# A change to a kernel

A Trainium2 kernel in raw Bass. Each change is traced through the code before it is run; then its result is given, and at the end why.

## The inputs

The reference program's inputs, by name, type and shape:

~~~text
x: float32 [16, 128, 128]
ctx_1024: float32 [16, 128, 128]
L0_xattn_Wq: float32 [16, 128, 64]
L0_xattn_Wk: float32 [16, 128, 64]
L0_xattn_Wv: float32 [16, 128, 64]
L0_xattn_Wo: float32 [1024, 128]
L0_ffn_w_gate: float32 [352, 128]
L0_ffn_w_up: float32 [352, 128]
L0_ffn_w_down: float32 [128, 352]
L1_xattn_Wq: float32 [128, 1024]
L1_xattn_Wk: float32 [128, 1024]
L1_xattn_Wv: float32 [128, 1024]
L1_xattn_Wk_ip: float32 [128, 1024]
L1_xattn_Wv_ip: float32 [128, 1024]
L1_xattn_Wo: float32 [1024, 128]
L1_xattn_bo: float32 [128]
L1_ffn_rw1: float32 [128, 512]
L1_ffn_rb1: float32 [512]
L1_ffn_rw2: float32 [512, 8]
L1_ffn_rb2: float32 [8]
L1_ffn_w1: float32 [8, 128, 512]
L1_ffn_b1: float32 [8, 512]
L1_ffn_w2: float32 [8, 512, 128]
L1_ffn_b2: float32 [8, 128]
~~~

## The kernel

This version passes the check below. Parts that the changes do not touch are left out, as marked.

~~~python
import math
from contextlib import ExitStack
import concourse.bass as bass
from concourse import mybir
ALU = mybir.AluOpType
ACT = mybir.ActivationFunctionType
AX_X = mybir.AxisListType.X
F32 = mybir.dt.float32
F32R = mybir.dt.float32r
I32 = mybir.dt.int32
U32 = mybir.dt.uint32
P = 128
B, S, D = 16, 128, 128
H, HD = 16, 64
INNER = H * HD
PAIR = 2
GROUPS = B // PAIR
HB = 4
BLOCKS = H // HB
STEPS = BLOCKS * 2
TILES = HB * HD // P
TEXT = 77
# ... lines 23 to 25 left out
E, HID, TOPK = 8, 512, 2
KT_HID = HID // P
QUAD = 4
QUADS = B // QUAD
# ... lines 30 to 41 left out
NT = TOPK * B * S // P + E - 1
PARTS = [(0, PAIR), (PAIR, PAIR), (QUAD, QUAD), (2 * QUAD, QUAD), (3 * QUAD, QUAD)]
UNITS = [(0, QUAD), (QUAD, QUAD), (2 * QUAD, QUAD), (3 * QUAD, PAIR), (3 * QUAD + PAIR, PAIR)]
EARLY_U = 3
EARLY_ROWS = TOPK * UNITS[EARLY_U][0] * S
NT_EARLY = -((E * (P - 1) - EARLY_ROWS) // P)
SPARE = E - 1
RW_GROUPS = GROUPS // 2
ROW = D + 1
# ... lines 51 to 56 stand in the diff
    keep = ExitStack()
    def sem(name):
        return keep.enter_context(nc.semaphore(name))
# ... lines 60 to 63 left out
    with keep:
        x_sb = sbuf("x_sb", [P, B, D])
# ... lines 66 to 107 left out
        xn_sb = [sbuf(f"xn_sb{i}", [P, QUAD, D], F32, mem) for i in range(2)]
# ... lines 109 to 114 left out
        ysum = sbuf("ysum", [P, B, TOPK, D])
# ... lines 116 to 157 left out
        gate_p = sbuf("gate_p", [P, 4, B])
# ... lines 159 to 184 left out
        scores = [sbuf(f"scores{i}", [P, HB, S], F32, mem) for i in range(4)]
# ... lines 186 to 190 left out
        neg_max = sbuf("neg_max", [P, 4, 2, HB], F32, mem)
        sums = sbuf("sums", [P, 4, 2, HB], F32, mem)
# ... lines 193 to 195 left out
        ps_scores = psum_banks(["ps_s0", "ps_s1"], mem)
# ... lines 197 to 208 left out
        py = psum_banks(["py0", "py1"], mem)
# ... lines 210 to 237 left out
        s_y = [sem(f"y_loaded{q}") for q in range(QUADS)]
        class Chain:
# ... lines 240 to 246 left out
            def link(self, ins):
                ins.then_inc(self.sem, 1)
                self.n = self.n + 1
                self.eng.wait_ge(self.sem, self.n)
        def wait_pos(eng, s, n):
            if not isinstance(n, int) or n > 0:
                eng.wait_ge(s, n)
# ... lines 254 to 260 stand in the diff
               "v_ready", "q_copied", "k_copied", "v_copied", "ctx_staged", "max_ready", "sum_ready",
               "w_quant", "wT_ready", "w_hi", "w_lo", "centerA", "msA", "rstdA", "xq", "tA", "hiA", "loA", "gate",
               "tanh", "gate_read", "up", "h", "hq", "hT", "hT_copied", "down", "x_ffn", "centerC", "msC", "rstdC", "xnC",
               "tC", "hiC", "loC", "centerD", "msD", "rstdD", "xnD", "tD", "hiD", "loD")}
        NG = 2 * GROUPS
        SEGS = [[(0, S)], [(0, TEXT), (TEXT, S)]]
# ... lines 267 to 275 left out
        FFN_FROM, FFN_TO = 2 * STEPS, (NG - 1) * STEPS - 4
        D_AT = [(81, 83, 84, 85), (91, 93, 94, 95), (101, 103, 104, 105), (106, 107, 108, 109), (111, 112, 113, 114),
                (116, 117, 118, 119), (124, 125, 126, 127), (NG * STEPS + 4,)]
        BIAS_AT = 98
        ROUTE_FROM = (114, 117, 120, NG * STEPS)
        LIST_AT = ROUTE_FROM[EARLY_U - 1] + 4
        TAIL = NG * STEPS + 2
        def d_at(N):
            for d, at in enumerate(D_AT):
                if N in at:
                    return {"s": 4 + at.index(N), "d": d}
            return {"s": None, "d": None}
        def routes(N):
            return [(u, N - at) for u, at in enumerate(ROUTE_FROM) if 0 <= N - at <= 4]
# ... lines 290 to 299 left out
        def trunk(eng, step):
            def at(G, s):
                N = G * STEPS + s
                step(G, G % GROUPS, s, G // GROUPS, 1 if G > GROUPS else 0, first=G == 0, last=G == NG - 1,
                     nxt=1 if G >= GROUPS - 1 else 0, f=ffn_at(N), fd=d_at(N))
            for N in range(TAIL):
                G = min(N // STEPS, NG - 1)
                at(G, N - G * STEPS)
            return lambda N: at(NG - 1, N - (NG - 1) * STEPS)
# ... lines 309 to 332 left out
        def quad(q):
            return slice(q * QUAD, (q + 1) * QUAD)
# ... lines 335 to 368 left out
        def part_high(act, p):
            act.wait_ge(s_ctxp, p + 1)
            nc.scalar.activation(ctx_view(ctxT_hi, p), ctx_psum(p), ACT.Copy).then_inc(s_ctx_hi, 1)
            act.wait_ge(NS["xnT"], p + 1)
            nc.scalar.activation(xnT_hi[:, span(p), :], xn_psum(p), ACT.Copy).then_inc(NS["hi"], 1)
        def w0_high(act, j):
            i, cols = w0_half(j)
            act.wait_ge(s_w0[j], 16)
            nc.scalar.activation(l0_hi[:, i, cols], w_raw[i][:, cols], ACT.Copy).then_inc(s_split0_hi, 1)
# ... lines 378 to 385 left out
        def statistics(dve, p):
            b0, nb = PARTS[p]
            dve.wait_ge(s_x[p], 16)
            for b in range(b0, b0 + nb):
                ins = nc.vector.bn_stats(stats[:, b, :], x_sb[:, b, :])
            ins.then_inc(norm_chain, 1)
            dve.wait_ge(norm_chain, 2 * p + 1)
            for b in range(b0, b0 + nb):
                ins = nc.vector.bn_aggr(mean_var[:, b, :], stats[:, b, :])
            ins.then_inc(norm_chain, 1)
            dve.wait_ge(norm_chain, 2 * p + 2)
            nc.vector.tensor_scalar(rstd[:, span(p)], mean_var[:, span(p), 1], EPS, None,
                                    ALU.add).then_inc(NS["stats"], 1)
        def normalise(dve, p):
            b0, nb = PARTS[p]
            dve.wait_ge(NS["rstd"], p + 1)
            for b in range(b0, b0 + nb):
                ins = nc.vector.tensor_scalar(xn_sb[p % 2][:, b - b0, :], x_sb[:, b, :], mean_var[:, b, 0:1],
# ... lines 404 to 417 left out
        def setup_vector(dve):
            statistics(dve, 0)
            normalise(dve, 0)
            w0_low(dve, 0)
            part_low(dve, 0)
# ... lines 423 to 428 stand in the diff
            b0, nb = PARTS[p]
            wait_pos(pool, NS["xnT"], p - 1)
            nc.gpsimd.tensor_tensor(xn_sb[p % 2][:, 0:nb, :], x_sb[:, span(p), :],
                                    over_width(mean_var[:, span(p), 0], nb), ALU.subtract).then_inc(NS["centred"], 1)
        def scale_part(pool, p):
            b0, nb = PARTS[p]
            pool.wait_ge(NS["rstd"], p + 1)
            pool.wait_ge(NS["centred"], p)
            nc.gpsimd.tensor_tensor(xn_sb[p % 2][:, 0:nb, :], xn_sb[p % 2][:, 0:nb, :],
                                    over_width(rstd[:, span(p)], nb), ALU.mult).then_inc(NS["xn"], 1)
        def rstd_part(pool, p):
            pool.wait_ge(NS["stats"], p + 1)
            nc.gpsimd.tensor_tensor(rstd[:, span(p)], rstd[:, span(p)], minus_half[:, span(p)],
                                    ALU.pow).then_inc(NS["rstd"], 1)
        def weights_transpose(pe, N):
            if N in WT_AT[:2]:
                i = WT_AT.index(N)
                pe.wait_ge(SS["w_quant"], i + 1)
                pe.wait_ge(s_ctx_lo if i else NS["lo"], len(PARTS))
                for t, (r0, rn) in enumerate(FT):
                    ins = nc.tensor.transpose(pf[i][:, r0:r0 + rn], fw_raw[0:rn, i, t, :], ident[0:rn, 0:rn])
                ins.then_inc(SS["wT_ready"], 1)
            if N == WT_AT[2]:
                pe.wait_ge(SS["w_quant"], 3)
                pe.wait_ge(SS["w_lo"], 1)
                for t, (r0, rn) in enumerate(FT):
                    ins = nc.tensor.transpose(pf[0][0:rn, t * P:(t + 1) * P], dw_raw[:, r0:r0 + rn], ident[:, :])
                ins.then_inc(SS["wT_ready"], 1)
        def weights_high(act, N):
            if N in WT_AT[:2]:
                i = WT_AT.index(N)
                act.wait_ge(SS["wT_ready"], i + 1)
                nc.scalar.activation(guT_hi[:, i, :], pf[i][:, 0:FF], ACT.Copy).then_inc(SS["w_hi"], 1)
            if N == WT_AT[2]:
                act.wait_ge(SS["wT_ready"], 3)
                for t, (r0, rn) in enumerate(FT):
                    ins = nc.scalar.activation(dnT[0:rn, t, :], pf[0][0:rn, t * P:(t + 1) * P], ACT.Copy)
                ins.then_inc(SS["w_hi"], 1)
        def weights_low(dve, N):
            if N in WT_LOW:
                i = WT_LOW.index(N)
# ... lines 470 to 472 left out
        def trunk_tensor(pe):
# ... lines 474 to 619 left out
            def ranks(u, with_totals):
# ... lines 621 to 635 left out
                if with_totals:
                    pe.wait_ge(MS["counted"], u + 1)
                    ins = nc.tensor.matmul(pf[1][:, QUAD * E:(QUAD + 1) * E], ones_pp[:, :], counts[:, u, :],
# ... lines 639 to 668 left out
            def step(G, g, s, lay, prev, first=False, last=False, nxt=None, f=None, fd=None):
# ... lines 670 to 673 left out
                if s < STEPS:
                    hb, par = s // 2, s % 2
                    m = G * BLOCKS + hb
                    if par == 0:
                        pe.wait_ge(SS["q_copied"], m + 1)
                        pe.wait_ge(SS["k_copied"], k_upto(m + 1))
                    if par == 0:
                        l2 = prev if s < 2 else lay
# ... lines 682 to 688 stand in the diff
                                for half in range(2):
                                    rows = slice(HD * half, HD * half + HD)
                                    ins = nc.tensor.matmul(ps_scores[half][:, j * S:(j + 1) * S],
                                                           QT[hb % 2][rows, t, bb, :], k_home(m)[rows, t, bb, :],
                                                           start=True, stop=True)
                                    if j == HB - 1:
# ... lines 695 to 697 left out
                if s < STEPS:
                    if par == 1:
                        project_v(m, G, hb, lay, last and hb == BLOCKS - 1)
                    elif hb + 1 < BLOCKS:
                        project_q(m + 1, g, hb + 1, lay)
                        project_k(m + 1, g, hb + 1, lay)
                    elif not last:
# ... lines 705 to 718 left out
                if (s >= 2 or not first) and s - 2 < STEPS:
                    pe.wait_ge(SS["probs_ready"], n - 1)
# ... lines 721 to 725 left out
                    for j in range(HB):
# ... lines 727 to 730 left out
                if s % 2 == 0 and (s >= 4 or not first) and s < STEPS + 4:
# ... lines 732 to 736 left out
                    for bb in range(PAIR):
                        for t in range(TILES):
                            for par in range(2):
                                i = t * 2 + par
                                ins = nc.tensor.matmul(
                                    ps_heads[par * HD:(par + 1) * HD, (bb * TILES + t) * S:(bb * TILES + t + 1) * S],
# ... lines 743 to 772 left out
        def trunk_scalar(act):
            def copy_q(m, hb):
                act.wait_ge(SS["q_ready"], m + 1)
                nc.scalar.activation(QT[hb % 2][:, :, :, :].rearrange("p t b s -> p (t b s)"),
                                     q_bank(m)[:, :], ACT.Copy,
                                     scale=float(HD) ** -0.5).then_inc(SS["q_copied"], 1)
            def copy_k(m, hb):
                if m < GROUPS * BLOCKS:
                    act.wait_ge(SS["k_ready"], m + 1)
                    nc.scalar.activation(KT[hb % 2][:, :, :, :],
                                         k_bank(m, 0)[:, :].rearrange("p (t s b) -> p t b s", t=TILES, b=PAIR),
                                         ACT.Copy).then_inc(SS["k_copied"], 1)
# ... lines 785 to 794 left out
            def mean_square(g, which, src, name):
                act.wait_ge(SS["center" + name], g + 1)
                wait_pos(act, SS["rstd" + name], 2 * g - 1)
                for b in range(PAIR):
                    ins = nc.scalar.activation(fsq[:, b, :], src[:, b, :], ACT.Square, scale=float(D) ** -0.5,
                                               accum_out=fms[:, which, b:b + 1])
                ins.then_inc(SS["ms" + name], 1)
            def high(g, bank, name):
                act.wait_ge(SS["t" + name], g + 1)
                nc.scalar.activation(xnT_hi[:, bass.ds(g * PAIR, PAIR), :],
                                     bank[:, 0:PAIR * S].rearrange("p (b s) -> p b s", b=PAIR),
                                     ACT.Copy).then_inc(SS["hi" + name], 1)
# ... lines 807 to 811 left out
            def slot(s, n, a, c):
                if s == 0 and a is not None:
                    act.wait_ge(SS["tA"], a + 1)
                    wait_pos(act, SS["up"], a)
                    nc.scalar.activation(fqT_hi[:, :, :].rearrange("p b s -> p (b s)"), pf[0][:, 0:PAIR * S],
                                         ACT.Copy).then_inc(SS["hiA"], 1)
                if s == 2 and c is not None:
                    for b in range(PAIR):
# ... lines 820 to 824 left out
                        nc.scalar.activation(hqT[0:FT[2][1], b, 2, :], pf[b][0:FT[2][1], 2 * S:3 * S],
                                             ACT.Copy).then_inc(SS["hT_copied"], 1)
                if s == 4 and a is not None:
                    act.wait_ge(SS["gate"], a + 1)
                    wait_pos(act, SS["h"], a)
                    for b in range(PAIR):
                        ins = nc.scalar.activation(silu_h[:, b, :], pf[b][:, 0:FF], ACT.Tanh, scale=0.5)
# ... lines 832 to 834 left out
            def router_half(u, k):
# ... lines 836 to 838 left out
                nc.scalar.activation(hidT[k][:, :, :].rearrange("p b s -> p (b s)"), pf[0][:, :], ACT.Identity,
                                     bias=rbT[:, 1, k:k + 1], scale=0.5).then_inc(MS["r_half"], 1)
# ... lines 841 to 844 left out
            def router_silu(u, k):
# ... lines 846 to 849 left out
                nc.scalar.activation(hidT[k][:, 0:nb, :].rearrange("p b s -> p (b s)"), pf[k % 2][:, 0:nb * S], ACT.Silu,
                                     bias=rbT[:, 0, k:k + 1]).then_inc(MS["r_silu"], 1)
# ... lines 852 to 865 left out
            def copy_heads(s, G, first):
                if (s >= 4 or not first) and s < STEPS + 4:
# ... lines 868 to 870 left out
                    nc.scalar.activation(headsT[:, :, :, :].rearrange("p b t s -> p (b t s)"),
                                         ps_heads[:, :], ACT.Copy).then_inc(SS["heads_copied"], 1)
            def copy_probs(n, s, G, first):
                if (s >= 2 or not first) and s - 2 < STEPS:
                    act.wait_ge(SS["pT_ready"], n - 1)
                    wait_pos(act, SS["heads_ready"], G * BLOCKS + (s - 6) // 2 + 1)
                    nc.scalar.activation(probsT[(s - 2) % 4][:, :, :].rearrange("p h s -> p (h s)"),
                                         ps_pT[:, :], ACT.Copy).then_inc(SS["pT_copied"], 1)
# ... lines 879 to 884 stand in the diff
                    if par == 0 and (hb + 1 < BLOCKS or not last):
                        copy_q(m + 1, (hb + 1) % BLOCKS)
                early_slot(**f)
                if fd["s"] == 6:
                    mean_square(fd["d"], 2, fz, "D")
# ... lines 890 to 896 stand in the diff
                    if par == 1:
                        act.wait_ge(SS["v_ready"], m + 1)
                        wait_pos(act, SS["heads_ready"], m - 1)
                        nc.scalar.activation(V[hb % 2][:, :, :].rearrange("p b d -> p (b d)"),
                                             v_bank(m)[:, :], ACT.Copy).then_inc(SS["v_copied"], 1)
                    if lay == 0:
                        act.wait_ge(SS["max_ready"], n + 1)
                        for j in range(HB):
# ... lines 905 to 912 stand in the diff
                for p, t in parts_at(n):
                    if t == 3:
                        part_high(act, p)
# ... lines 916 to 922 stand in the diff
                if fd["s"] == 7:
                    high(fd["d"], ps_pT, "D")
# ... lines 925 to 935 left out
        def trunk_vector(dve):
            chain = Chain(dve, "t_chain")
            def update_x(mr, g):
# ... lines 939 to 942 left out
                xs = x_sb[:, bass.ds(g * PAIR, PAIR), :]
                nc.vector.tensor_tensor(xs, ps_heads[:, 0:PAIR * D].rearrange("p (b d) -> p b d", b=PAIR), xs,
                                        ALU.add).then_inc(SS["x_updated"], 1)
            def over_keys(v, width):
                return v.rearrange("p (h a) -> p h a", a=1).broadcast_to([P, HB, width])
# ... lines 948 to 1009 left out
            def center(which, dst, xs, name):
                chain.need()
                nc.vector.scalar_tensor_tensor(out=dst[:, :, :], in0=bc_d(fmean[:, which, :]), scalar=-1.0 / D,
                                               in1=xs, op0=ALU.mult, op1=ALU.add).then_inc(SS["center" + name], 1)
# ... lines 1014 to 1028 left out
            def x_plus(c):
                if c is not None:
                    dve.wait_ge(SS["down"], c + 1)
                    nc.vector.tensor_tensor(x_of(c), pf[1][:, 0:PAIR * D].rearrange("p (b d) -> p b d", b=PAIR),
                                            x_of(c), ALU.add).then_inc(SS["x_ffn"], 1)
            def slot(s, part, n=None, a=None, c=None, d=None):
# ... lines 1035 to 1103 left out
                if a is not None:
                    if at == (4, 3):
                        dve.wait_ge(SS["tanh"], a + 1)
                        for b in range(PAIR):
                            ins = nc.vector.scalar_tensor_tensor(out=silu_h[:, b, :], in0=silu_h[:, b, :], scalar=1.0,
                                                                 in1=pf[b][:, 0:FF], op0=ALU.add, op1=ALU.mult)
# ... lines 1110 to 1125 left out
            def bank_of(par):
                return ps_scores[par][:, :].rearrange("p (h s) -> p h s", h=HB)
            def masked_scores(n, s):
                dve.wait_ge(SS["scores_ready"], n + 1)
                wait_pos(dve, SS["probs_ready"], n - 3)
                nc.vector.tensor_tensor(scores[s % 4][:, :, :], bank_of(s % 2),
                                        causal[:, :].rearrange("p (a s) -> p a s", a=1).broadcast_to([P, HB, S]),
                                        ALU.add).then_inc(SS["masked"], 1)
            def row_max(s, src, lay):
                for i, (k0, k1) in enumerate(SEGS[lay]):
                    ins = nc.vector.tensor_reduce(neg_max[:, s % 4, i, :], src[:, :, k0:k1], AX_X, ALU.max,
# ... lines 1137 to 1153 stand in the diff
                wait_pos(dve, SS["probs_ready"], n - 3)
                dve.wait_ge(SS["max_ready"], n + 1)
                for i, (k0, k1) in enumerate(SEGS[1]):
                    ins = nc.vector.tensor_tensor(scores[s % 4][:, :, k0:k1], bank_of(s % 2)[:, :, k0:k1],
                                                  over_keys(neg_max[:, s % 4, i, :], k1 - k0), ALU.add)
                ins.then_inc(SS["shifted"], 1)
            def step(G, g, s, lay, prev, first=False, last=False, nxt=None, f=None, fd=None):
                n = G * STEPS + s
                def part(i):
                    if i == 0:
                        weights_low(dve, n)
                    if i in (2, 3) and QUANT_FROM <= n < QUANT_TO:
                        now = [k for k in range(21) if QUANT_FROM + k * (QUANT_TO - QUANT_FROM) // 21 == n]
# ... lines 1167 to 1179 stand in the diff
                p4, before = (s - 1) % 4, prev if s == 0 else lay
                has_sums = (s >= 1 or not first) and s - 1 < STEPS
                if has_sums and s % 2 == 0:
                    exp_sums(n, p4, before)
# ... lines 1184 to 1188 left out
                if s < STEPS and s % 2 == 0:
                    if lay == 0:
                        masked_scores(n, s)
                        if has_sums:
                            invert_sums(n, p4, before)
                        masked_scores(n + 1, s + 1)
                        for par in range(2):
                            dve.wait_ge(SS["masked"], n + par + 1)
                            row_max(s + par, scores[(s + par) % 4][:, :, :], lay)
                    else:
                        dve.wait_ge(SS["scores_ready"], n + 1)
                        row_max(s, bank_of(0), lay)
                        if has_sums:
# ... lines 1202 to 1209 stand in the diff
                part(1)
                for u, t in routes(n):
                    route(u, t)
                if n == LIST_AT:
                    early_list()
                if has_sums and (s % 2 == 1 or s >= STEPS):
                    invert_sums(n, p4, before)
# ... lines 1217 to 1232 left out
            def router_product(q, k):
                dve.wait_ge(MS["r_tanh"], q * KT_HID + k + 1)
                nc.vector.scalar_tensor_tensor(out=hidT[k][:, :, :], in0=r_tanh[k % 2][:, :, :], scalar=1.0,
                                               in1=hidT[k][:, :, :], op0=ALU.add, op1=ALU.mult).then_inc(MS["r_silu"], 1)
            def choose(u):
                b0, nb = UNITS[u]
                if u == 0:
                    dve.wait_ge(MS["const"], 3)
                    chain.link(nc.vector.tensor_tensor(
# ... lines 1242 to 1245 left out
                chain.link(nc.vector.tensor_tensor(
                    logits[:, bs, :], pf[1][:, 0:nb * E].rearrange("p (b e) -> p b e", b=nb),
                    rb2_bc[:, :].rearrange("p (a e) -> p a e", a=1).broadcast_to([P, nb, E]), ALU.add))
                for b in range(b0, b0 + nb):
                    ins = nc.vector.max(top_val[:, b, :], logits[:, b, :])
                chain.link(ins)
                for b in range(b0, b0 + nb):
                    ins = nc.vector.max_index(top_idx[:, b, :], top_val[:, b, :], logits[:, b, :])
                chain.link(ins)
                chain.link(nc.vector.tensor_copy(idx_f[:, bs, :], top_idx[:, bs, 0:TOPK]))
                chain.link(nc.vector.tensor_tensor(
                    pick[:, 0:nb, :, :], idx_f[:, bs, :].rearrange("p b (j a) -> p b j a", a=1)
                    .broadcast_to([P, nb, TOPK, E]),
                    iota_e[:, :].rearrange("p (a c e) -> p a c e", a=1, c=1).broadcast_to([P, nb, TOPK, E]),
                    ALU.is_equal))
                wait_pos(dve, MS["rank"], u)
                nc.vector.tensor_tensor(chosen[:, 0:nb, :], pick[:, 0:nb, 0, :], pick[:, 0:nb, 1, :],
                                        ALU.add).then_inc(MS["chosen"], 1)
                dve.wait_ge(MS["chosen"], u + 1)
                by_e = chosen[:, 0:nb, :].rearrange("p b e -> p e b")
                if u > 0:
                    chain.link(nc.vector.tensor_reduce(tiles_e[:, :], by_e, AX_X, ALU.add))
                    dve.wait_ge(MS["counted"], u)
                    nc.vector.tensor_tensor(counts[:, u, :], counts[:, u - 1, :], tiles_e[:, :],
                                            ALU.add).then_inc(MS["counted"], 1)
                else:
                    nc.vector.tensor_reduce(counts[:, 0, :], by_e, AX_X, ALU.add).then_inc(MS["counted"], 1)
# ... lines 1273 to 1296 left out
            def finish_list(i0, n, cum, step_e, first_of):
# ... lines 1298 to 1302 left out
                nc.vector.scalar_tensor_tensor(out=tile_row[:, at], in0=tile_f[:, 0, at], scalar=float(REGION),
                                               in1=tile_f[:, 2, at], op0=ALU.mult, op1=ALU.add).then_inc(MS["list"], 1)
# ... lines 1305 to 1336 left out
        def trunk_gpsimd(pool):
            def stage(G, g, lay):
                if lay == 0:
                    pool.wait_ge(s_ctx_lo, part_of(g) + 1)
                for i, (k0, k1) in enumerate(SEGS[lay]):
                    for st, src in ((st_hi, ctxT_hi), (st_lo, ctxT_lo)):
                        ins = nc.gpsimd.tensor_copy(st[i][:, :, k0:k1],
                                                    src[:, bass.ds(g, 1), k0:k1, :].rearrange("p g s b -> p (g b) s"))
                ins.then_inc(SS["ctx_staged"], 1)
            def rstd_of(g, which, name):
                pool.wait_ge(SS["ms" + name], g + 1)
                nc.gpsimd.tensor_tensor(frstd[:, which, :], fms[:, which, :], eps_sb[:, :],
                                        ALU.add).then_inc(SS["rstd" + name], 1)
# ... lines 1350 to 1357 left out
            def step(G, g, s, lay, prev, first=False, last=False, nxt=None, f=None, fd=None):
# ... lines 1359 to 1361 left out
                if fd["s"] == 6 and n < ROUTE_FROM[0]:
                    rstd_of(fd["d"], 2, "D")
                if (s >= 1 or not first) and s - 1 < STEPS:
# ... lines 1365 to 1367 left out
                    for i, (k0, k1) in enumerate(SEGS[prev if s == 0 else lay]):
                        ins = nc.gpsimd.tensor_tensor(probs[(s - 1) % 2][:, :, k0:k1], scores[r][:, :, k0:k1],
                                                      rsums[:, r, i, :].rearrange("p (h a) -> p h a", a=1)
                                                      .broadcast_to([P, HB, k1 - k0]), ALU.mult)
                    ins.then_inc(SS["probs_ready"], 1)
                if fd["s"] == 6 and n >= ROUTE_FROM[0]:
# ... lines 1374 to 1389 left out
                if splits and s == s_low:
                    cols = bass.ds(g * per, per)
                    pool.wait_ge(split, 2 * g + 1)
# ... lines 1393 to 1402 stand in the diff
                blank(n - GROUPS * STEPS)
                if n >= ROUTE_FROM[0]:
                    dispatch_constants(n - ROUTE_FROM[0])
                if n in TWIN_AT:
                    twin(TWIN_AT.index(n))
                for u in range(EARLY_U):
                    if n in SEND_AT[u]:
                        for i in SEND_AT[u][n]:
                            send(u, i // TOPK, i % TOPK)
# ... lines 1412 to 1418 left out
            def add_bias(g):
# ... lines 1420 to 1422 left out
                xg = x_sb[:, g * PAIR:(g + 1) * PAIR, :]
                nc.gpsimd.tensor_tensor(xg, xg, bo_bc[:, :].rearrange("p (a d) -> p a d", a=1)
                                        .broadcast_to([P, PAIR, D]), ALU.add).then_inc(SS["x_biased"], 1)
            def clear_ids(e):
                nc.gpsimd.iota(xs[1][:, :, D].bitcast(I32), pattern=[[P, B]], base=TOPK * REGION + e * REGION,
                               channel_multiplier=1).then_inc(s_blank, 1)
            def blank(t):
# ... lines 1430 to 1436 left out
                if t == STEPS + 2 * (E + 1) + 2:
                    pool.wait_ge(s_slots, 16 * (E + 1))
                    for j in range(TOPK):
                        ins = nc.gpsimd.iota(xs[j][:, :, D].bitcast(I32), pattern=[[TOPK, B]], base=j,
                                             channel_multiplier=TOPK * B)
# ... lines 1442 to 1469 left out
            TWIN_AT = (110, 113, 119, 127)
            SEND_AT = [{118: range(0, 3), 119: range(3, 6), 120: range(6, 8)},
# ... lines 1472 to 1479 stand in the diff
            nb = E * KT_HID + KT_HID
            pe.wait_ge(s_small, 16 * 6)
            nc.tensor.transpose(ps_pT[:, 0:nb], bias_rows[:, :], ident[0:nb, 0:nb]).then_inc(MS["bias"], 1)
        def bias_copy(act):
            act.wait_ge(MS["bias"], 1)
            act.wait_ge(SS["x_updated"], GROUPS * BLOCKS)
            nc.scalar.activation(w1b[:, :, HID:W1_COLS], ps_pT[:, 0:E * KT_HID].rearrange("p (e k) -> p e k", e=E),
                                 ACT.Copy)
            nc.scalar.activation(rbT[:, 0, :], ps_pT[:, E * KT_HID:E * KT_HID + KT_HID], ACT.Copy)
            nc.scalar.activation(rbT[:, 1, :], ps_pT[:, E * KT_HID:E * KT_HID + KT_HID], ACT.Copy,
                                 scale=0.5).then_inc(MS["bias_copied"], 1)
        def moe_tensor(pe, pieces):
# ... lines 1492 to 1507 left out
            def turn(i):
                if i < 2:
                    pe.wait_ge(SS["v_copied"], NG * BLOCKS)
                if i == 2:
                    pe.wait_ge(SS["x_updated"], NG * BLOCKS)
                pe.wait_ge(s_xt[i % RING], 16 * (i // RING + 1))
                wait_pos(pe, MS["xT"], i - 1)
                nc.tensor.transpose(px_of(i)[:, 0:S], xt[i % RING][:, 0:D], ident[:, :]).then_inc(MS["x_up"], 1)
            def up(i):
# ... lines 1517 to 1523 stand in the diff
                    ins = nc.tensor.matmul(ph[k // 2][:, (k % 2) * P:(k % 2 + 1) * P],
                                           w1s[i % 3][:, 0, k * P:(k + 1) * P], xT[i % 2][:, :], start=True, stop=True)
                    if k % 2 == 1:
                        ins.then_inc(MS["eh"], 1)
            def down(i):
                pe.wait_ge(MS["w2s"], i + 1)
                wait_pos(pe, MS["y_out"], i - 1)
# ... lines 1531 to 1547 left out
        def moe_scalar(act, pieces):
# ... lines 1549 to 1558 left out
            def turned(i):
# ... lines 1560 to 1562 left out
                nc.scalar.activation(xT[i % 2][:, :], bank[:, 0:S], ACT.Copy).then_inc(MS["xT"], 1)
# ... lines 1564 to 1567 left out
            for i in range(NT):
# ... lines 1569 to 1572 left out
                for k in range(KT_HID):
                    if k % 2 == 0:
                        act.wait_ge(MS["eh"], 2 * i + k // 2 + 1)
# ... lines 1576 to 1581 stand in the diff
            def scatter(i):
                pool.wait_ge(MS["y_out"], i + 1)
                nc.gpsimd.indirect_dma_start(
# ... lines 1585 to 1588 left out
            for j in range(TOPK):
                send(U - 1, 0, j)
            rstd_of(GROUPS - 1, 2, "D")
            for j in range(TOPK):
                send(U - 1, 1, j)
            twin(U)
            for i in range(NT):
                if 9 <= i < 9 + PAIR * TOPK:
                    send(U, (i - 9) // TOPK, (i - 9) % TOPK)
                scatter(i)
                if i == 17:
                    pool.wait_ge(MS["dif"], 1)
                    nc.gpsimd.tensor_tensor(gate_p[:, 1, :], euler[:, :], gate_p[:, 0, :],
                                            ALU.pow).then_inc(MS["exp"], 1)
        def moe_vector(dve, pieces):
# ... lines 1604 to 1606 left out
            def gate_difference():
                nc.vector.tensor_tensor(gate_p[:, 0, :], top_val[:, :, 1], top_val[:, :, 0],
                                        ALU.subtract).then_inc(MS["dif"], 1)
            def gate_values():
                dve.wait_ge(MS["exp"], 1)
                chain.link(nc.vector.tensor_scalar(gate_p[:, 0, :], gate_p[:, 1, :], 1.0, None, ALU.add))
                chain.link(nc.vector.reciprocal(gate_p[:, 2, :], gate_p[:, 0, :]))
                nc.vector.tensor_tensor(gate_p[:, 3, :], gate_p[:, 1, :], gate_p[:, 2, :],
                                        ALU.mult).then_inc(MS["gates"], 1)
# ... lines 1616 to 1620 left out
            def stage_w2(i, e):
                wait_pos(dve, MS["y"], i - 2)
                wait_pos(dve, MS["y_out"], i - 2)
                nc.vector.tensor_copy(w2s[i % 3][:, :, :], w2b[:, bass.ds(e, 1), :]).then_inc(MS["w2s"], 1)
            def y_out(i):
# ... lines 1626 to 1628 left out
                nc.vector.tensor_tensor(ysb[i % YB][:, :], py[i % 2][:, 0:D], w2s[i % 3][:, 0, KT_HID * D:W2_COLS],
                                        ALU.add).then_inc(MS["y_out"], 1)
# ... lines 1631 to 1653 left out
            dve.wait_ge(SS["v_ready"], NG * BLOCKS)
# ... lines 1655 to 1662 left out
            for i in range(NT):
# ... lines 1664 to 1669 left out
                    stage_w2(i + 1, e[i + 1])
                if i > 0:
                    y_out(i - 1)
# ... lines 1673 to 1679 stand in the diff
                        ins = nc.vector.scalar_tensor_tensor(out=x_sb[:, b, :], in0=ysum[:, b, j, :],
                                                             scalar=gate_p[:, 2 + j, b:b + 1], in1=x_sb[:, b, :],
                                                             op0=ALU.mult, op1=ALU.add)
# ... lines 1683 to 1690 stand in the diff
        @block.sync
        def _(sp):
            def load_x(p):
                sp.dma_start(x_sb[:, span(p), :], x[span(p), :, :].rearrange("b s d -> s b d")).then_inc(s_x[p], 16)
# ... lines 1695 to 1702 left out
            load_x(0)
            load_w0(0)
            load_ctx(0)
            load_w0(1)
# ... lines 1707 to 1715 stand in the diff
                sp.dma_start(fw_raw[:, i, 0:2, :],
                             w[0:2 * P, :].rearrange("(t p) n -> p t n", p=P)).then_inc(s_fw[i], 16)
# ... lines 1718 to 1722 left out
            for p in (3, 4):
                load_x(p)
# ... lines 1725 to 1743 left out
            for part in range(2):
                if part == 1:
                    sp.wait_ge(SS["scores_ready"], NG * STEPS)
# ... lines 1747 to 1760 left out
            sp.wait_ge(SS["v_ready"], NG * BLOCKS)
            for i in range(NT):
                if i == NT_EARLY:
                    sp.wait_ge(MS["list"], 2)
                    sp.wait_ge(s_sent_late, 16 * (TOPK * B - EARLY_ROWS // P))
                load_tile(i)
            for i in range(YB):
                sp.wait_ge(s_ysc[i], 16 * ((NT - i + YB - 1) // YB))
            sp.wait_ge(SS["v_ready"], NG * BLOCKS)
            for q in range(QUADS):
# ... lines 1771 to 1779 stand in the diff
            nc.gpsimd.memset(ident[:, :], 0.0).then_inc(s_const, 1)
            nc.gpsimd.memset(fw_raw[:, :, 2, :], 0.0).then_inc(s_fz, 1)
            nc.gpsimd.memset(causal[:, :], 0.0)
# ... lines 1783 to 1793 left out
            rstd_part(pool, 0)
            moe_gpsimd(pool, trunk_gpsimd(pool))
        @block.scalar
        def _(act):
            nc.scalar.preload_act_table(ACT.Exp)
# ... lines 1799 to 1828 left out
~~~

## The check

Each version is built for the chip and then run in the instruction-level simulator with its race detector on. The run must end, and the outputs must be finite and agree with the reference within bounds. A version can fail by a data race, a semaphore race, a deadlock, NaN or inf, wrong values, a read of memory that it has not written, or a refusal by the build. The simulator fills memory that was never written with NaN and refuses most reads of bytes that still belong to an earlier tile.

## Change 1, to the kernel above

~~~diff
--- before.py
+++ after.py
@@ -51,6 +51,8 @@
 YROWS = TOPK * REGION + SLOTS + SPARE * P
 RING = 8
 YB = 6
+DVE_QUADS, ACT_QUADS = (0, 2), (1, 3)
+STORE_ORDER = DVE_QUADS + ACT_QUADS
 def build_program(nc, x, ctx_in, L0_Wq, L0_Wk, L0_Wv, L0_Wo, w_gate, w_up, w_down,
                   L1_Wq, L1_Wk, L1_Wv, L1_Wk_ip, L1_Wv_ip, L1_Wo, L1_bo,
                   rw1, rb1, rw2, rb2, w1, b1, w2, b2, out):
@@ -254,7 +256,7 @@
         MS = {k: sem(f"m_{k}") for k in
               ("tokens", "twins", "const", "rh", "r_half", "r_tanh", "r_silu", "lg", "lg_copied", "top", "dif", "exp", "gates", "bias", "bias_copied",
                "chosen", "counted", "rank", "slots", "list", "x_up", "xT", "w1s", "w2s", "eh", "h", "y",
-               "rows", "y_out", "x_final")}
+               "rows", "y_out", "x_final", "weighed")}
         SS = {k: sem(k) for k in
               ("scores_ready", "masked", "shifted", "exp_ready", "sums_ready", "probs_ready", "pT_ready",
                "pT_copied", "heads_ready", "heads_copied", "out_ready", "x_updated", "x_biased", "q_ready", "k_ready",
@@ -423,6 +425,7 @@
             for j in (1, 2):
                 w0_low(dve, j)
             statistics(dve, 1)
+            statistics(dve, 2)
         def over_width(v, nb):
             return v.rearrange("p (b a) -> p b a", a=1).broadcast_to([P, nb, D])
         def center_part(pool, p):
@@ -682,7 +685,8 @@
                         if l2 == 0:
                             wait_pos(pe, SS["masked"], n)
                         else:
-                            wait_pos(pe, SS["shifted"], g * STEPS + s)
+                            pe.wait_ge(SS["exp_ready"], n - 1)
+                            wait_pos(pe, SS["shifted"], m - GROUPS * BLOCKS)
                         for t in range(TILES):
                             for bb in range(PAIR):
                                 j = t * PAIR + bb
@@ -879,6 +883,7 @@
             def step(G, g, s, lay, prev, first=False, last=False, nxt=None, f=None, fd=None):
                 n = G * STEPS + s
                 heads_first = lay == 0 and HEADS_FROM <= n
+                probs_first = s % 2 == 0 and n < ROUTE_FROM[0]
                 if s < STEPS:
                     hb, par = s // 2, s % 2
                     m = G * BLOCKS + hb
@@ -890,7 +895,7 @@
                 if s < STEPS:
                     if par == 0 and (hb + 1 < BLOCKS or not last):
                         copy_k(m + 1, (hb + 1) % BLOCKS)
-                    if par == 0:
+                    if probs_first:
                         copy_probs(n, s, G, first)
                     if heads_first and par == 0:
                         copy_heads(s, G, first)
@@ -905,8 +910,17 @@
                             ins = nc.scalar.activation(scores[s % 4][:, j, :], scores[s % 4][:, j, :], ACT.Exp,
                                                        bias=neg_max[:, s % 4, 0, j:j + 1],
                                                        accum_out=sums[:, s % 4, 0, j:j + 1])
+                    elif par == 0:
+                        act.wait_ge(SS["max_ready"], n + 1)
+                        act.wait_ge(SS["probs_ready"], n - 3)
+                        for j in range(HB):
+                            for i, (k0, k1) in enumerate(SEGS[1]):
+                                ins = nc.scalar.activation(scores[s % 4][:, j, k0:k1],
+                                                           ps_scores[0][:, j * S + k0:j * S + k1], ACT.Exp,
+                                                           bias=neg_max[:, s % 4, i, j:j + 1],
+                                                           accum_out=sums[:, s % 4, i, j:j + 1])
                     else:
-                        act.wait_ge(SS["shifted"], g * STEPS + s + 1)
+                        act.wait_ge(SS["shifted"], m - GROUPS * BLOCKS + 1)
                         ins = nc.scalar.activation(scores[s % 4][:, :, :], scores[s % 4][:, :, :], ACT.Exp)
                     ins.then_inc(SS["exp_ready"], 1)
                 weights_high(act, n)
@@ -916,7 +930,7 @@
                 slot(**f)
                 for u, t in routes(n):
                     route_mid(u, t)
-                if s % 2 == 1 or s >= STEPS:
+                if not probs_first:
                     copy_probs(n, s, G, first)
                 if s % 2 == 0 and not heads_first:
                     copy_heads(s, G, first)
@@ -1137,17 +1151,17 @@
                                                   negate=True)
                 ins.then_inc(SS["max_ready"], 1)
             def exp_sums(n, p4, lay):
-                if lay == 0:
+                if lay == 0 or p4 % 2 == 0:
                     return
                 dve.wait_ge(SS["exp_ready"], n)
                 for i, (k0, k1) in enumerate(SEGS[lay]):
                     ins = nc.vector.tensor_reduce(sums[:, p4, i, :], scores[p4][:, :, k0:k1], AX_X, ALU.add)
                 ins.then_inc(SS["sum_ready"], 1)
             def invert_sums(n, p4, lay):
-                if lay == 0:
+                if lay == 0 or p4 % 2 == 0:
                     dve.wait_ge(SS["exp_ready"], n)
                 else:
-                    dve.wait_ge(SS["sum_ready"], n - GROUPS * STEPS)
+                    dve.wait_ge(SS["sum_ready"], (n - GROUPS * STEPS) // 2)
                 nc.vector.reciprocal(rsums[:, p4, 0:len(SEGS[lay]), :],
                                      sums[:, p4, 0:len(SEGS[lay]), :]).then_inc(SS["sums_ready"], 1)
             def shifted_scores(n, s):
@@ -1167,13 +1181,13 @@
                         if i - 2 < len(now):
                             quantise_weights(now[i - 2])
                     for p, t in parts_at(n):
-                        if t == 0 and i == 3:
+                        if t == 0 and i == 3 and p > 2:
                             statistics(dve, p)
                         if t == 4 and i == 0:
                             part_low(dve, p)
                     if n == 0 and i in (2, 3):
                         w0_low(dve, i + 1)
-                    if n == 1 and i == 2:
+                    if n == 2 and i == 2:
                         w0_low(dve, 5)
                     slot(part=i, **f)
                     slot(part=i, **fd)
@@ -1202,8 +1216,7 @@
                             invert_sums(n, p4, before)
                         dve.wait_ge(SS["scores_ready"], n + 2)
                         row_max(s + 1, bank_of(1), lay)
-                        for par in range(2):
-                            shifted_scores(n + par, s + par)
+                        shifted_scores(n + 1, s + 1)
                 part(0)
                 if has_sums and s % 2 == 1:
                     exp_sums(n, p4, before)
@@ -1393,10 +1406,10 @@
                     nc.gpsimd.tensor_tensor(lo[:, cols], big_raw[:, cols], hi[:, cols].bitcast(F32),
                                             ALU.subtract).then_inc(split, 1)
                 for p, t in parts_at(n):
-                    if t == 1:
+                    if t == 1 and p > 2:
                         rstd_part(pool, p)
                         center_part(pool, p)
-                    if t == 2:
+                    if t == 2 and p > 2:
                         scale_part(pool, p)
                 if lay == 1 and s == 0:
                     add_bias(g)
@@ -1472,8 +1485,10 @@
                        {121: range(0, 3), 122: range(3, 6), 123: range(6, 8)},
                        {124: range(0, 2), 125: range(2, 4), 126: range(4, 6), 128: range(6, 8)}]
             stage(0, 0, 0)
-            rstd_part(pool, 1)
-            center_part(pool, 1)
+            for p in (1, 2):
+                rstd_part(pool, p)
+                center_part(pool, p)
+                scale_part(pool, p)
             return trunk(pool, step), rstd_of, twin, send
         RH = slice(0, HID)
         def bias_transpose(pe):
@@ -1517,7 +1532,8 @@
                 pe.wait_ge(MS["xT"], i + 1)
                 pe.wait_ge(MS["w1s"], i + 1)
                 if i == 0:
-                    pe.wait_ge(SS["shifted"], GROUPS * STEPS)
+                    pe.wait_ge(SS["exp_ready"], NG * STEPS - 1)
+                    pe.wait_ge(SS["shifted"], GROUPS * BLOCKS)
                 for k in range(KT_HID):
                     if k % 2 == 0:
                         wait_pos(pe, MS["h"], (i - 1) * KT_HID + k + 2)
@@ -1576,6 +1592,14 @@
                     nc.scalar.activation(hT[i % 2][:, k, :], ph[k // 2][:, (k % 2) * P:(k % 2 + 1) * P],
                                          ACT.Silu, bias=w1s[i % 3][:, 0, HID + k:HID + k + 1]).then_inc(MS["h"], 1)
                 piece(i)
+            act.wait_ge(MS["gates"], 1)
+            for q in ACT_QUADS:
+                act.wait_ge(s_y[q], 16)
+                for j in range(TOPK):
+                    for b in range(q * QUAD, (q + 1) * QUAD):
+                        ins = nc.scalar.activation(ysum[:, b, j, :], ysum[:, b, j, :], ACT.Copy,
+                                                   scale=gate_p[:, 2 + j, b:b + 1])
+                    ins.then_inc(MS["weighed"], 1)
         def moe_gpsimd(pool, pieces):
             tail, rstd_of, twin, send = pieces
             U = len(UNITS) - 1
@@ -1673,7 +1697,7 @@
                 piece(i)
             y_out(NT - 1)
             dve.wait_ge(MS["gates"], 1)
-            for q in range(QUADS):
+            for q in DVE_QUADS:
                 dve.wait_ge(s_y[q], 16)
                 for j in range(TOPK):
                     for b in range(q * QUAD, (q + 1) * QUAD):
@@ -1683,8 +1707,16 @@
                     if j == 0:
                         chain.link(ins)
                 ins.then_inc(MS["x_final"], 1)
+            for i, q in enumerate(ACT_QUADS):
+                for j in range(TOPK):
+                    dve.wait_ge(MS["weighed"], i * TOPK + j + 1)
+                    ins = nc.vector.tensor_tensor(x_sb[:, quad(q), :], x_sb[:, quad(q), :], ysum[:, quad(q), j, :],
+                                                  ALU.add)
+                    if j == 0:
+                        chain.link(ins)
+                ins.then_inc(MS["x_final"], 1)
         def store(sp, q):
-            sp.wait_ge(MS["x_final"], q + 1)
+            sp.wait_ge(MS["x_final"], STORE_ORDER.index(q) + 1)
             sp.dma_start(out.rearrange("b s d -> s b d")[:, bass.ds(q * QUAD, QUAD), :],
                          x_sb[:, bass.ds(q * QUAD, QUAD), :]).then_inc(s_out, 16)
         block = keep.enter_context(nc.Block())
@@ -1707,9 +1739,9 @@
             load_w0(2)
             load_x(1)
             load_ctx(1)
+            load_x(2)
             for j in (3, 4, 5):
                 load_w0(j)
-            load_x(2)
             load_ctx(2)
             sp.wait_ge(s_fz, 1)
             for i, w in enumerate((w_gate, w_up)):
@@ -1771,9 +1803,8 @@
                 sp.dma_start(ysum[:, quad(q), :, :],
                              y_dram[0:TOPK * REGION, :].rearrange("(p b j) d -> p b j d", p=P, j=TOPK)[:, quad(q), :, :])\
                     .then_inc(s_y[q], 16)
-            for q in range(QUADS - 1):
+            for q in STORE_ORDER:
                 store(sp, q)
-            store(sp, QUADS - 1)
             sp.wait_ge(s_out, 16 * QUADS)
         @block.gpsimd
         def _(pool):
~~~

### Trace

**Step 1. Hunks in order.**
- Header: `DVE_QUADS`, `ACT_QUADS`, `STORE_ORDER` = (0, 2, 1, 3); new semaphore `weighed`.
- `setup_vector`: `statistics(dve, 2)` is added.
- PE scores: the layer-1 wait on `ps_scores` becomes `exp_ready` plus a per-pair `shifted`.
- ACT step: `probs_first` moves even-step `copy_probs` from n = 114; even layer-1 steps take Exp straight from `ps_scores[0]`, writing `scores` and `sums`; the odd-step `shifted` count changes.
- DVE: `exp_sums` skips even p4; `invert_sums` counts `sum_ready` per pair; one `shifted_scores` per pair; part 2 statistics leave the loop; `w0_low(dve, 5)` moves from n = 1 to n = 2.
- Pool: parts 1 and 2 are wholly prepared in setup.
- MoE `up(0)`: new bank waits. ACT weighs quads 1 and 3 in `ysum`; DVE adds them; stores are reordered.
- SP: `load_x(2)` moves ahead of `load_w0(3..5)`.

**Step 2. May PE overwrite a score bank still being read?**
PE writes banks 0 and 1 at even n. Bank 0's last reader is ACT's Exp of step n-2. `exp_ready` rises once per step, so step n-2 brings it to n-1, exactly `pe.wait_ge(SS["exp_ready"], n - 1)`. Bank 1's last reader is `shifted_scores` of step n-1, one increment per pair.

GROUPS·BLOCKS = 32 and GROUPS·STEPS = 64. At n = 64, `l2 = prev` is 0, so `masked` ≥ 64 applies. At n = 66, m = 33: `exp_ready` ≥ 65 and `shifted` ≥ 1, both from pair 64/65. At n = 126, m = 63: 125 and 31. Each bank's `row_max` precedes its last reader through `max_ready`. Both banks are covered.

**Step 3. Can ACT and DVE meet in one PSUM bank?**
ACT reads bank 0 after `act.wait_ge(SS["max_ready"], n + 1)`, which rises on the last `tensor_reduce` of bank 0; DVE executes in queue order. DVE then reads only bank 1, for `row_max(s + 1, ...)` and the shift. The next read of bank 0 by DVE waits for new scores, which PE wrote only after `exp_ready`. Different banks do not collide, so the PSUM rule of the Trainium skill (no two engines in one bank and quadrant at once) is kept.

**Step 4. The slot buffers `scores`, `sums`, `neg_max`.**
ACT at n writes `scores[s % 4]` after `probs_ready` ≥ n-3, meaning the Pool multiply of step n-4 is done. That multiply consumes the `rsums` made from the same `sums` slot; Pool's own wait for `sums_ready` is on lines left out, yet the multiply reads that reciprocal.

Does DVE overwrite `neg_max` while ACT still reads it as bias? `row_max` of n waits `scores_ready`, which in turn follows `exp_ready` ≥ n-1, so step n-4 has finished. At n = 64 the PE wait is on `masked`, but DVE's `invert_sums` at n = 63 has already waited `exp_ready` ≥ 63, covering step 60. No overwrite is open.

**Step 5. Sum counts.**
n = 64: p4 = 3, `before` = 0, so `exp_ready` ≥ 64. n = 65: p4 = 0 skips the reduction and waits `exp_ready` ≥ 65, after ACT's accumulators. n = 66: p4 = 1 reduces, `sum_ready` = 1, wait (66-64)//2 = 1. n = 72: four odd steps, wait 4. n = 128 (s = 8, p4 = 3): wait 32, the 32nd reduction just issued. ACT's `accum_out` fills both segments i and all four j, so `sums` has no unwritten column. ACT's odd wait: n = 65 needs `shifted` 1, n = 127 needs 32. Exact.

**Step 6. Does the score wait make a cycle?**
PE at n needs ACT's step n-2, which needs DVE's `row_max` of n-2 and Pool's step n-5 (`probs_ready` ≥ n-5). DVE's `row_max` of n-2 needs PE scores of n-2 and earlier exponentials. All edges go backwards.

**Step 7. Moved `copy_probs`.**
At even n ≥ 114, and at s ≥ STEPS, it runs once, under `if not probs_first:`; for even n < 114 only the first call. It now follows Exp, `slot` and `route_mid`. PE heads at n use probabilities of n-4 and n-3, copied at n-2 and n-1, so PE does not need this copy for heads. It still precedes `high(fd["d"], ps_pT, "D")`.

Could `route_mid` or `slot` wait on PE work queued behind a transpose into `ps_pT` needing this copy? At n = 114, D step 7, route (0, 0) and possibly an FFN slot coincide. Odd steps already had this order, including D step 7 at 119 with route (1, 2). PE's order of these at 114 is on lines left out, so this place is not fully closed.

**Step 8. Setup.**
DVE order is statistics 0, 1, 2, so `norm_chain` waits are 5 and 6 for p = 2. `load_x(2)` now precedes `load_w0(3)`.

Pool: `center_part` 1 has no `xnT` wait; `scale_part` 1 waits `centred` ≥ 1. Part 2 waits `stats` ≥ 3, `xnT` ≥ 1 before reusing `xn_sb[0]`, and `centred` ≥ 2. PE's turn of part 0 needs DVE's `normalise(dve, 0)`, ahead in DVE's queue. Part 3 then finds `centred` ≥ 3 met by its own centre. The guards `p > 2` prevent a second increment.

`w0_low(5)` at n = 2: which half it is stands on left-out lines. Two blocks fit in a half, so a second half is first wanted for block 2; project_q/k run at s = 2, project_v of block 2 at s = 5. With j = 3, 4, 5 as q, k, v this is in time; the mapping itself is unseen.

**Step 9. `up(0)`.**
`exp_ready` ≥ 127 covers step 126, the last read of bank 0; `shifted` ≥ 32 covers bank 1's last shift. Both totals are reached.

**Step 10. Weighing on ACT.**
ACT waits `gates` ≥ 1, whose increment follows gate rows 2 and 3, and `s_y[1]`, then `s_y[3]`. Input and output are the same SBUF range, elementwise, with a per-partition fp32 scale, which the Trainium skill's ScalarE page allows as a pointer operand. `weighed` reaches 1, 2, 3, 4; DVE waits i·2+j+1, namely the same. `chain.link` orders the j = 0 add before j = 1 on the same quad.

`x_final` rises for quads 0, 2, 1, 3; `store` waits 1, 2, 3, 4 in that order. DVE's own quads touch different columns of `ysum`. Both adds are [P, 4, D] in SBUF from partition 0.

**Step 11. Forecast.**
No printed line yields a fault. The riskiest new access is ACT's read of `ps_scores[0]`, closed by `pe.wait_ge(SS["exp_ready"], n - 1)`. What remains is PE's queue order around n = 114 and the half mapping of `w0_low(5)`, either of which could only show as a hang. A pass is forecast.

Verdict before the run: it passes the check (chance of passing: 78 in 100).

### Result

The version passed the check. It also gave the right result on a Trainium2 chip.

## Why change 1 passed

A near version deadlocked:

~~~text
DeadlockException: Deadlock detected!
simulate(): machine quiescent with 28 timeline(s) still parked — deadlock:
  core 0 I-12326: parked on SemWait { wait: SyncWait { sync_type: semaphore, id: 240, ant_name: Some("rstdD"), wait_mode: sem_ge_imm, wait_value: Some(16), wait_reg: None }, receive_overhead_ns: 7 }
  core 0 I-13557: parked on SemWait { wait: SyncWait { sync_type: semaphore, id: 147, ant_name: Some("tile_scattered0"), wait_mode: sem_ge_imm, wait_value: Some(16), wait_reg: None }, receive_overhead_ns: 0 }
[cut]
~~~

From that version to this one:

~~~diff
--- before.py
+++ after.py
@@ -1533,5 +1533,6 @@
                 pe.wait_ge(MS["w1s"], i + 1)
                 if i == 0:
-                    pe.wait_ge(SS["shifted"], GROUPS * STEPS)
+                    pe.wait_ge(SS["exp_ready"], NG * STEPS - 1)
+                    pe.wait_ge(SS["shifted"], GROUPS * BLOCKS)
                 for k in range(KT_HID):
                     if k % 2 == 0:
~~~

The place most easily broken is the total that `up(0)` asks of `shifted`. The change leaves one `shifted_scores(n + 1, s + 1)` per pair of layer-1 steps, where the loop `for par in range(2)` issued two. Layer 1 has GROUPS·STEPS = 64 steps, so `shifted` now ends at 32, not 64.

The near version keeps `pe.wait_ge(SS["shifted"], GROUPS * STEPS)`, that is 64, which 32 increments cannot meet. PE stops at its first expert matmul. The rule follows from the code: a wait above the total of all increments is never met.

The two printed waits, `rstdD` at 16 and `tile_scattered0` at 16, are likely downstream: `scatter` waits for `y_out`, which needs the experts. The printed part does not name the PE wait on `shifted`, and the lines leading to `rstdD` 16 are left out.

The passing version waits for `shifted` ≥ GROUPS·BLOCKS = 32 and `exp_ready` ≥ NG·STEPS − 1 = 127. The second wait names ACT as the new last reader of bank 0: count 127 covers step 126. Which banks `ph` uses stands on left-out lines, and the runs shown do not test this wait alone. In the kernel before the change, 64 shifts met the old wait.

The trace in hindsight. The forecast was right. Step 9 decided it, with step 2's count of one `shifted` increment per pair: both waits of `up(0)`, 127 and 32, are within the totals 128 and 32. Step 9 did not say that the old wait of 64 would hang.



Step 8's "Two blocks fit in a half" and the timing of `w0_low(5)` rested on left-out lines, as did PE's queue order near n = 114 in step 7. Step 11's claim that these "could only show as a hang" was a guess. The pass settles both doubts for this version in the simulator; the separate chip run gave the right result.

To carry over. When a change halves how often a semaphore is incremented, recount the total and compare every wait on it, including one far off in a later phase such as `up(0)`. Where the last reader of a PSUM bank moves to another engine, check that the bank's next writer also waits for that reader.
